# A change to a kernel

A Trainium2 kernel in raw Bass. Each change is traced through the code before it is run; then its result is given, and at the end why.

## The kernel

This version passes the check below. Parts that the changes do not touch are left out, as marked.

~~~python
from contextlib import ExitStack
import concourse.bass as bass
from concourse import mybir
F32 = mybir.dt.float32
BF16 = mybir.dt.bfloat16
I32 = mybir.dt.int32
U32 = mybir.dt.uint32
ALU = mybir.AluOpType
ACT = mybir.ActivationFunctionType
AX_X = mybir.AxisListType.X
P = 128
def vit_tower_kernel(nc, x_t, w_t, sw_t, w_cols, w3_t, bias_rows, w_qv, w_out, sel_t, keys, values,
                     pos, out):
    HALVES, _, T = x_t.shape
    SEQS, L, D = out.shape
    HID = w_t.shape[-1]
    HEADS, HD = 8, D // 8
    E = keys.shape[1]
    TILES = T // P
    GT = 4
    GROUPS = TILES // GT
    GTOK = GT * P
    GSEQ = GTOK // L
    GB = (3, 3, 2)
    BLOCKS = len(GB)
    BT = tuple(GT * n for n in GB)
    BTM = max(BT)
    LAST = tuple(sum(GB[:b + 1]) - 1 for b in range(BLOCKS))
    FIRST = tuple(GT * (LAST[b] + 1) - BT[b] for b in range(BLOCKS))
    assert LAST[-1] == GROUPS - 1
    SCH = tuple(-(-(2 * bt + E - 1) // GT) for bt in BT)
    CHUNKS = sum(SCH)
    COMBINE_AT = 20
    KR = 4
    assert LAST[-2] == GROUPS - 3
    HP = 32
    VW = HD + 1
    VROW = 3 * 2 * VW + 64
    assert L == 64 and D == 128 and HID == 128 and HALVES == 2
    EPS = 1e-5
    V_BANK = (6,) * (BLOCKS - 2) + (2, 3)
    N_BANK = (5,) * (BLOCKS - 2) + (1, 5)
    ROW_BANK, HID_BANK, Y_BANK = 0, 4, 2
    def x2_at(g):
        return 0 if g == GROUPS - 1 else 1
    def bank_of(g):
        return 6 if g == GROUPS - 1 else 7
    def block_chunk(n):
        b = 0
        while n >= SCH[b]:
            n -= SCH[b]
            b += 1
        return b, n
    def block_of(t):
        return max(b for b in range(BLOCKS) if t >= FIRST[b])
    xg_dram = [nc.dram_tensor(f"xg_rows{b}", [SCH[b] * GTOK, D], F32, kind="Internal").ap()
               for b in range(BLOCKS)]
    y_dram = [nc.dram_tensor(f"y_rows{b}", [SCH[b] * GTOK, D], F32, kind="Internal").ap()
               for b in range(BLOCKS)]
    with ExitStack() as ctx:
        def sb(name, shape, dt=F32):
            return ctx.enter_context(nc.sbuf_tensor(name, shape, dt))
        def sem(name):
            return ctx.enter_context(nc.semaphore(name))
        banks = [ctx.enter_context(nc.psum_tensor(f"bank{i}", [P, 512], F32)) for i in range(8)]
        keys_sb = sb("keys_sb", [P, E, HID])
        values_sb = sb("values_sb", [P, E, D])
        h = sb("h", [P, TILES, D])
        xn = sb("xn", [P, TILES, D])
        ident = sb("ident", [P, P])
        seq_ones = sb("seq_ones", [P, P])
        tri = sb("tri", [P, P], BF16)
        ones_bf = sb("ones_bf", [P, P], BF16)
        iota_e = sb("iota_e", [P, E])
        part_no = sb("part_no", [P, 1])
        onesE = sb("onesE", [P, E])
        half = sb("half", [P, 6])
        mhalf = sb("mhalf", [P, GT])
        zeros = sb("zeros", [P, GT * D])
        wn_t = sb("wn_t", [P, 2, 2, HID])
        swn_t = sb("swn_t", [P, 2, 2, HID])
        cols = sb("cols", [P, 10])
        f_abs = sb("f_abs", [P, 6])
        f_sgn = sb("f_sgn", [P, 6])
        eo_diag = sb("eo_diag", [P, 2, HID])
        ones_f = sb("ones_f", [P, P])
        tiny = sb("tiny", [P, 1])
        shift = sb("shift", [P, 2, GT])
        sb_eo = sb("sb_eo", [P, 2])
        bn_col = sb("bn_col", [P, 2])
        w3T = sb("w3T", [P, D])
        base = sb("base", [P, D])
        bias_b = sb("bias_b", [P, 2, D])
        wqv = sb("wqv", [P, 2 * D])
        wp2 = sb("wp2", [P, 2, D])
        selT = sb("selT", [P, E])
        hot = sb("hot", [P, 2, TILES, E], BF16)
        mask = sb("mask", [P, TILES, E], BF16)
        topw = sb("topw", [P, TILES, 2])
        pos_u = sb("pos_u", [P, 2, TILES], U32)
        etab = sb("etab", [1, BLOCKS, P], I32)
        bmaxsq = sb("bmaxsq", [P, TILES])
        seqmax = sb("seqmax", [TILES // 2, 3, 2])
        seqmax_b = sb("seqmax_b", [TILES // 2, P])
        XS = 2 * T
        arena_a = sb("arena_a", [P, XS])
        xT = arena_a[:, :].rearrange("p (f t) -> p f t", f=2)
        bT = arena_a[:, 0:2 * 2 * GTOK].rearrange("p (u f t) -> p u f t", u=2, f=2)
        probs = arena_a[:, 2 * 2 * GTOK:2 * 2 * GTOK + 4 * GTOK].rearrange("p (r t f j) -> p r t f j", r=4, t=GT, f=2)
        arena_b = sb("arena_b", [P, 10 * 1024 + 512])
        mish = arena_b[:, 0:2 * 4 * GTOK].rearrange("p (u k t) -> p u k t", u=2, k=4)
        XR = 6
        o = 8 * GTOK
        xg = arena_a[:, o:o + XR * GTOK].rearrange("p (u t d) -> p u t d", u=XR, t=GT)
        o += XR * GTOK
        xgT = arena_a[:, o:o + 2 * GTOK].rearrange("p (u t) -> p u t", u=2)
        assert o + 2 * GTOK <= XS
        keyc = sb("keyc", [P, KR, GT, HID])
        hexT = sb("hexT", [P, 2, GTOK])
        yb = sb("yb", [P, 2, GT, D])
        o = 0
        def part(n):
            nonlocal o
            o += n
            return arena_b[:, o - n:o]
        xnT = part(2 * GTOK).rearrange("p (u t) -> p u t", u=2)
        sq = part(GTOK)
        aT = part(2 * 2 * GTOK).rearrange("p (u f t) -> p u f t", u=2, f=2)
        o_sb = part(2 * GTOK).rearrange("p (u t b j d) -> p u t b j d", u=2, t=GT, b=2, j=4)
        o = 2 * 6 * GTOK
        vbd = part(2 * GT * 2 * VROW).rearrange("p (u t b v) -> p u t b v", u=2, t=GT, b=2)
        x2T = part(2 * GTOK).rearrange("p (u t) -> p u t", u=2)
        oT = x2T
        a_tok = sb("a_tok", [P, 2, GT, HEADS, HP])
        b_tok = sb("b_tok", [P, 2, GT, HEADS, HP])
        v8 = sb("v8", [P, 2, GT * HEADS])
        c8 = sb("c8", [P, 2, 3, GT * HEADS])
        rden = sb("rden", [P, 2, 2 * HEADS])
        stats = sb("stats", [P, GT, 6])
        mv = sb("mv", [P, 2, GT, 2])
        veps = sb("veps", [P, 2, GT])
        rstd = sb("rstd", [P, 2, GT])
        all_mv = sb("all_mv", [P, TILES, 2])
        sel = sb("sel", [P, 2, GT, E])
        minus_w = sb("minus_w", [P, GT, 2])
        m8 = sb("m8", [P, GT, 8])
        i8 = sb("i8", [P, GT, 8], U32)
        idxf = sb("idxf", [P, GT, 2])
        count_up = sb("count_up", [P, E], I32)
        units = sb("units", [P, E + 1], I32)
        first_unit = sb("first_unit", [P, E], BF16)
        begun = sb("begun", [P, E])
        prod = sb("prod", [P, 2, 2, BTM // 2, E])
        posf = sb("posf", [P, 2, 2, BTM // 2])
        ecol = sb("ecol", [P, 1])
        YR, OR = 8, 4
        yg = arena_a[:, 0:YR * 2 * D].rearrange("p (r k d) -> p r k d", r=YR, k=2)
        ob = arena_a[:, YR * 2 * D:(YR * 2 + OR * GT) * D].rearrange("p (u t d) -> p u t d", u=OR, t=GT)
        names = ("ld_small ld_w ld_rows ld_attn ld_exp ld_x0 ld_x1 ld_x2 ld_x3 ld_x4 ld_x5 ld_x6 ld_x7 "
                 "tok_zero zero_done c_pool c_dve s_prep s_ones s_bg s_abs s_powed s_diag s_eo_ps s_wn lin_ps "
                 "m_gate m_min m_exp m_square m_log m_rec m_gi m_u w3_ps h_done ln_stat "
                 "ln_mv ln_eps ln_rstd ln_shift ln_xn hb_done n2_ps bm_s bm_ps bm_dve xT_in_psum "
                 "xT_copied qv_in_psum q_copied q_squared v_copied q_norms q_rows_done seq_norm_ps "
                 "norm_products root_first scale_steps b_rows_done aT_in_psum aT_copied bT_in_psum bT_low_copied "
                 "bT_high_copied scores_ready probs_ready heads_in_psum sums_inverted heads_done oT_in_psum "
                 "oT_copied proj_in_psum h_added ln2_stat ln2_mv ln2_eps ln2_log ln2_rstd ln2_xn x2T_in_psum "
                 "x2T_copied logits_ready sel_exp sel_plus_one sel_sigmoid top_values top_indices "
                 "top_indices_f hot_done mask_done counts_ps first_units slots_ps route_steps slots_done "
                 "tile_expert_col tile_expert_ps tile_expert_done scat0 scat1 scat2 scat3 xg_l0 xg_l1 xg_l2 xg_l3 "
                 "rowsT_in_psum rowsT_copied keys_copied hidden_ps hidden_done y_in_psum y_copied y_st0 "
                 "y_st1 gat0 gat1 gat2 gat3 gat4 gat5 gat6 gat7 xg_l4 xg_l5 first_added result_done "
                 "out_st0 out_st1 out_st2 out_st3").split()
        S = {n: sem(n) for n in names}
        block = ctx.enter_context(nc.Block())
        @block.sync
        def _(sp):
            def patches(n):
                ts = slice(GTOK * n, GTOK * n + GTOK)
                sp.dma_start(xT[:, :, ts], x_t[:, :, ts].rearrange("f p t -> p f t")).then_inc(S[f"ld_x{n}"], 16)
            sp.dma_start(cols[:, :], w_cols).then_inc(S["ld_small"], 16)
            sp.dma_start(wn_t[:, :, :, :], w_t.rearrange("a f p o -> p a f o")).then_inc(S["ld_w"], 16)
            sp.dma_start(swn_t[:, :, :, :], sw_t.rearrange("a f p o -> p a f o")).then_inc(S["ld_w"], 16)
            patches(0)
            sp.dma_start(w3T[:, :], w3_t).then_inc(S["ld_rows"], 16)
            sp.dma_start(base[:, :], pos).then_inc(S["ld_rows"], 16)
            sp.dma_start(bias_b[:, :, :], bias_rows.partition_broadcast(P)).then_inc(S["ld_rows"], 16)
            for n in range(1, GROUPS):
                patches(n)
            sp.dma_start(wqv[:, :], w_qv).then_inc(S["ld_attn"], 16)
            sp.dma_start(selT[:, :], sel_t).then_inc(S["ld_attn"], 16)
            for b in range(2):
                sp.dma_start(wp2[L * b:L * b + L, :, :], w_out).then_inc(S["ld_attn"], 16)
            sp.dma_start(keys_sb[:, :, :], keys).then_inc(S["ld_exp"], 16)
            sp.dma_start(values_sb[:, :, :], values).then_inc(S["ld_exp"], 16)
            sp.wait_ge(S["c_dve"], 1)
            for b in range(BLOCKS):
                rows = xg_dram[b].rearrange("(c p t) d -> c p (t d)", p=P, t=GT)
                with sp.Fori(0, SCH[b]) as c:
                    sp.dma_start(rows[bass.ds(c, 1)].rearrange("a p x -> p (a x)"), zeros[:, :])\
                      .then_inc(S["zero_done"], 16)
            def load_chunk(n):
                b, c = block_chunk(n)
                if c == 0:
                    sp.wait_ge(S[f"scat{b}"], 2 * BT[b] * 16)
                if n >= XR:
                    sp.wait_ge(S["rowsT_in_psum"], n - XR + 1)
                sp.dma_start(xg[:, n % XR], xg_dram[b][c * GTOK:(c + 1) * GTOK, :].rearrange("(t p) d -> p t d", p=P))\
                  .then_inc(S[f"xg_l{n % XR}"], 16)
            def store_out(g):
                sp.wait_ge(S["result_done"], GT * (g + 1))
                sp.dma_start(out[g * GSEQ:(g + 1) * GSEQ].rearrange("(t b) l d -> (b l) t d", b=2), ob[:, g % OR])\
                  .then_inc(S[f"out_st{g % OR}"], 16)
            for n in range(CHUNKS):
                load_chunk(n)
            for g in range(GROUPS):
                store_out(g)
            for r in range(OR):
                sp.wait_ge(S[f"out_st{r}"], 16 * GROUPS // OR)
            sp.wait_ge(S["y_st0"], 16 * -(-CHUNKS // 2))
            sp.wait_ge(S["y_st1"], 16 * (CHUNKS // 2))
        @block.gpsimd
        def _(pool):
            pool.memset(ident[:, :], 0.0).then_inc(S["c_pool"], 1)
            pool.memset(ones_bf[:, :], 1.0).then_inc(S["c_pool"], 1)
            pool.memset(half[:, :], 0.5).then_inc(S["c_pool"], 1)
            pool.memset(mhalf[:, :], -0.5).then_inc(S["c_pool"], 1)
            pool.wait_ge(S["c_pool"], 4)
            pool.affine_select(out=ident[:, :], in_=ident[:, :], compare_op=ALU.not_equal, fill=1.0, base=0,
                               pattern=[[-1, P]], channel_multiplier=1).then_inc(S["c_pool"], 1)
            pool.affine_select(out=tri[:, :], in_=ones_bf[:, :], compare_op=ALU.is_gt, fill=0.0, base=0,
                               pattern=[[1, P]], channel_multiplier=-1).then_inc(S["c_pool"], 1)
            pool.iota(iota_e[:, :], pattern=[[1, E]], base=0, channel_multiplier=0,
                      allow_small_or_imprecise_dtypes=True).then_inc(S["c_pool"], 1)
            pool.iota(part_no[:, :], pattern=[[0, 1]], base=0, channel_multiplier=1,
                      allow_small_or_imprecise_dtypes=True).then_inc(S["c_pool"], 1)
            pool.memset(a_tok[:, :, :, :, :].rearrange("p u t h x -> p (u t h x)"), 0.0).then_inc(S["tok_zero"], 1)
            pool.wait_ge(S["s_abs"], 1)
            pool.tensor_tensor(f_abs[:, :], f_abs[:, :], half[:, 0:6], ALU.pow).then_inc(S["s_powed"], 1)
            def ln1_rstd(n):
                pool.wait_ge(S["ln_eps"], n + 1)
                pool.tensor_tensor(rstd[:, n % 2], veps[:, n % 2], mhalf[:, :], ALU.pow).then_inc(S["ln_rstd"], 1)
            def add_bproj(n):
                pool.wait_ge(S["ln_xn"], GT * (n + 1))
                ts = slice(GT * n, GT * n + GT)
                pool.tensor_tensor(h[:, ts], h[:, ts], bias_b[:, 1].unsqueeze(1).to_broadcast([P, GT, D]), ALU.add)\
                    .then_inc(S["hb_done"], 1)
            pool.wait_ge(S["s_wn"], 4)
            pool.memset(b_tok[:, :, :, :, :].rearrange("p u t h x -> p (u t h x)"), 0.0).then_inc(S["tok_zero"], 1)
            pool.wait_ge(S["tok_zero"], 2)
            pool.memset(a_tok[:, :, :, :, HD + 1:HD + 2].rearrange("p u t h x -> p (u t h) x"), 1.0)\
                .then_inc(S["tok_zero"], 1)
            pool.memset(vbd.rearrange("p u t b v -> p (u t b v)"), 0.0).then_inc(S["s_bg"], 1)
            for u in range(2):
                for b in range(2):
                    r = slice(L * b, L * b + L)
                    pool.wait_ge(S["s_bg"], 1 + 2 * u + b)
                    pool.memset(vbd[r, u, :, b, 0:HEADS * VW].rearrange("p t (h v) -> p t h v", v=VW)[:, :, :, HD:VW],
                                1.0).then_inc(S["s_bg"], 1)
            pool.wait_ge(S["s_bg"], 5)
            for n in range(GROUPS):
                ln1_rstd(n)
                if n >= 1:
                    add_bproj(n - 1)
            add_bproj(GROUPS - 1)
            def scatter(b, t, k):
                pool.indirect_dma_start(
                    xg_dram[b], bass.IndirectOffsetOnAxis(ap=pos_u[:, k, t:t + 1], axis=0),
                    xn[:, t, :], None).then_inc(S[f"scat{b}"], 16)
            def gather(t, k):
                pool.indirect_dma_start(
                    yg[:, t % YR, k, :], None,
                    y_dram[block_of(t)], bass.IndirectOffsetOnAxis(ap=pos_u[:, k, t:t + 1], axis=0))\
                    .then_inc(S[f"gat{t % YR}"], 16)
            pool.wait_ge(S["zero_done"], 16 * CHUNKS)
            for b in range(BLOCKS):
                for w in range(2):
                    pool.wait_ge(S["slots_done"], 2 * b + w + 1)
                    at = FIRST[b] + w * BT[b] // 2
                    for t in range(at, at + BT[b] // 2):
                        for k in range(2):
                            scatter(b, t, k)
            for t in range(TILES):
                if t in FIRST:
                    n = sum(SCH[:block_of(t) + 1])
                    pool.wait_ge(S["y_st0"], 16 * -(-n // 2))
                    pool.wait_ge(S["y_st1"], 16 * (n // 2))
                if t >= YR:
                    pool.wait_ge(S["result_done"], t - YR + 1)
                gather(t, 0)
                gather(t, 1)
        @block.scalar
        def _(act):
            def gate_in(n):
                u = n % 2
                act.wait_ge(S["lin_ps"], 2 * n + 1)
                if n >= 2:
                    act.wait_ge(S["m_gi"], n - 1)
                    act.wait_ge(S["m_min"], n - 1)
                act.activation(mish[:, u, 0], banks[2 + 2 * u][:, :], ACT.Identity, bias=bn_col[:, 0:1])\
                   .then_inc(S["m_gate"], 1)
            def gate_exp(n):
                u = n % 2
                act.wait_ge(S["m_min"], n + 1)
                act.activation(mish[:, u, 2], mish[:, u, 2], ACT.Exp).then_inc(S["m_exp"], 1)
            def gate_square(n):
                u = n % 2
                act.wait_ge(S["m_exp"], n + 1)
                act.activation(mish[:, u, 2], mish[:, u, 2], ACT.Square, bias=ones_f[:, 0:1]).then_inc(S["m_square"], 1)
            def gate_log(n):
                u = n % 2
                act.wait_ge(S["m_square"], n + 1)
                act.activation(mish[:, u, 2], mish[:, u, 2], ACT.Ln, bias=ones_f[:, 0:1]).then_inc(S["m_log"], 1)
            def gate_recip(n):
                u = n % 2
                act.wait_ge(S["m_log"], n + 1)
                act.activation(mish[:, u, 2], mish[:, u, 2], ACT.Exp, scale=-1.0).then_inc(S["m_rec"], 1)
            def ln1_apply(n):
                act.wait_ge(S["ln_shift"], n + 1)
                for t in range(GT):
                    act.activation(xn[:, GT * n + t], h[:, GT * n + t], ACT.Identity, bias=shift[:, n % 2, t:t + 1],
                                   scale=rstd[:, n % 2, t:t + 1]).then_inc(S["ln_xn"], 1)
            act.preload_act_table_set("natural_log_exp_and_others")
            act.wait_ge(S["c_pool"], 8)
            act.wait_ge(S["s_prep"], 5)
            for a in range(2):
                act.activation(eo_diag[:, a], ident[:, :], ACT.Copy, scale=f_abs[:, a:a + 1]).then_inc(S["s_diag"], 1)
            act.wait_ge(S["s_ones"], 3)
            act.wait_ge(S["s_wn"], 5)
            for n in range(GROUPS + 1):
                if n < GROUPS:
                    gate_in(n)
                if n >= 1:
                    gate_log(n - 1)
                if n < GROUPS:
                    gate_exp(n)
                if n >= 1:
# ... lines 337 to 341 left out
            def e_xT(g):
                act.wait_ge(S["xT_in_psum"], g + 1)
                if g >= 2:
                    act.wait_ge(S["qv_in_psum"], GT * (g - 1))
                act.activation(xnT[:, g % 2], banks[0][:, :], ACT.Copy).then_inc(S["xT_copied"], 1)
            def qv_half(q):
                return banks[1 + q][:, :].rearrange("p (t a h d) -> p t a h d", t=2, a=2, h=HEADS)
            def e_sq(g, q):
                if g >= 1:
                    act.wait_ge(S["q_norms"], g)
                act.wait_ge(S["qv_in_psum"], GT * g + 2 * q + 2)
                act.activation(sq[:, 256 * q:256 * q + 256].rearrange("p (t x) -> p t x", t=2),
                               qv_half(q)[:, :, 0].rearrange("p t h d -> p t (h d)"), ACT.Square).then_inc(S["q_squared"], 1)
            def e_q(g, q):
                if g == 0 and q == 0:
                    act.wait_ge(S["tok_zero"], 3)
                if g >= 2:
                    act.wait_ge(S["aT_in_psum"], 2 * (g - 1))
                    act.wait_ge(S["b_rows_done"], 3 * (g - 1))
                act.activation(a_tok[:, g % 2, 2 * q:2 * q + 2, :, 0:HD], qv_half(q)[:, :, 0], ACT.Copy)\
                   .then_inc(S["q_copied"], 1)
            def e_v(g, q):
                if g == 0 and q == 0:
                    act.wait_ge(S["s_bg"], 5)
                if g >= 2:
                    act.wait_ge(S["heads_in_psum"], 2 * (g - 1))
                for b in range(2):
                    r = slice(L * b, L * b + L)
                    act.activation(
                        vbd[r, g % 2, 2 * q:2 * q + 2, b, 0:HEADS * VW]
                        .rearrange("p t (h v) -> p t h v", v=VW)[:, :, :, 0:HD],
                        qv_half(q)[r, :, 1], ACT.Copy).then_inc(S["v_copied"], 1)
            def e_a(g):
                u = g % 2
                act.wait_ge(S["norm_products"], g + 1)
                act.activation(c8[:, u, 1], c8[:, u, 0], ACT.Ln, bias=tiny[:, 0:1]).then_inc(S["root_first"], 1)
                act.wait_ge(S["root_first"], 2 * g + 1)
                act.activation(c8[:, u, 1], c8[:, u, 1], ACT.Exp, scale=0.5).then_inc(S["root_first"], 1)
            def e_exp(g, r):
                act.wait_ge(S["scores_ready"], 2 * g + r // 2 + 1)
                if g >= 1:
                    act.wait_ge(S["heads_in_psum"], 2 * (g - 1) + r // 2 + 1)
                act.activation(probs[:, r].rearrange("p t f j -> p (t f j)"), banks[3 + r][:, :], ACT.Exp)\
                   .then_inc(S["probs_ready"], 1)
            def e_aT(g, f):
                act.wait_ge(S["aT_in_psum"], 2 * g + f + 1)
                if g >= 2:
                    act.wait_ge(S["scores_ready"], 2 * (g - 1))
                act.activation(aT[:, g % 2, f], banks[1 + f][:, :], ACT.Copy).then_inc(S["aT_copied"], 1)
            def e_bT(g):
                act.wait_ge(S["bT_in_psum"], 2 * g + 2)
                if g >= 2:
                    act.wait_ge(S["scores_ready"], 2 * (g - 1))
                act.activation(bT[:, g % 2, 1], banks[1][:, :], ACT.Copy).then_inc(S["bT_high_copied"], 1)
            def e_rstd2(g):
                act.wait_ge(S["ln2_eps"], g + 1)
                if g >= 2:
                    act.wait_ge(S["ln2_xn"], GT * (g - 1))
                act.activation(rstd[:, g % 2], veps[:, g % 2], ACT.Ln).then_inc(S["ln2_log"], 1)
                act.wait_ge(S["ln2_log"], g + 1)
                act.activation(rstd[:, g % 2], rstd[:, g % 2], ACT.Exp, scale=-0.5).then_inc(S["ln2_rstd"], 1)
            def e_oT(g):
                act.wait_ge(S["oT_in_psum"], g + 1)
                act.activation(oT[:, 0], banks[bank_of(g)][:, :], ACT.Copy).then_inc(S["oT_copied"], 1)
            def e_x2(g):
                act.wait_ge(S["x2T_in_psum"], g + 1)
                act.activation(x2T[:, x2_at(g)], banks[bank_of(g)][:, :], ACT.Copy).then_inc(S["x2T_copied"], 1)
            def e_sel(g):
                act.wait_ge(S["logits_ready"], g + 1)
                if g >= 1:
                    act.wait_ge(S["sel_plus_one"], g)
                act.activation(sel[:, 0].rearrange("p t e -> p (t e)"), banks[bank_of(g)][:, 0:GT * E], ACT.Exp, scale=-1.0)\
                   .then_inc(S["sel_exp"], 1)
# ... lines 415 to 458 left out
            def f_xT(n):
                act.wait_ge(S["rowsT_in_psum"], n + 1)
                if n >= 2:
                    act.wait_ge(S["hidden_ps"], n - 1)
                act.activation(xgT[:, n % 2], banks[ROW_BANK][:, :], ACT.Copy).then_inc(S["rowsT_copied"], 1)
            def f_h(n):
                act.wait_ge(S["hidden_ps"], n + 1)
                if n >= 2:
                    act.wait_ge(S["y_in_psum"], n - 1)
                act.activation(hexT[:, n % 2], banks[HID_BANK][:, :], ACT.Relu).then_inc(S["hidden_done"], 1)
            def f_y(n):
                act.wait_ge(S["y_in_psum"], n + 1)
                if n >= 2:
                    act.wait_ge(S[f"y_st{n % 2}"], 16 * (n // 2))
                act.activation(yb[:, n % 2].rearrange("p t d -> p (t d)"), banks[Y_BANK][:, :], ACT.Copy)\
                   .then_inc(S["y_copied"], 1)
            def store_chunk(n):
                b, c = block_chunk(n)
                act.wait_ge(S["y_copied"], n + 1)
                act.dma_start(y_dram[b][c * GTOK:(c + 1) * GTOK, :].rearrange("(t p) d -> p t d", p=P), yb[:, n % 2])\
                   .then_inc(S[f"y_st{n % 2}"], 16)
            G = GROUPS - 1
# ... lines 481 to 510 left out
            store_chunk(4)
            for n in range(5, CHUNKS):
                f_h(n)
                if n + 1 < CHUNKS:
                    f_xT(n + 1)
                f_y(n)
                store_chunk(n)
        @block.vector
        def _(dve):
# ... lines 520 to 530 left out
            dve.scalar_tensor_tensor(out=f_abs[:, :], in0=cols[:, 4:10], scalar=-1.0, in1=cols[:, 4:10],
                                     op0=ALU.mult, op1=ALU.max).then_inc(S["s_abs"], 1)
            dve.tensor_scalar(f_sgn[:, :], cols[:, 4:10], 0.0, None, ALU.is_lt).then_inc(S["s_prep"], 1)
            dve.wait_ge(S["s_prep"], 3)
# ... lines 535 to 554 left out
            def gate_min(n):
                u = n % 2
                dve.wait_ge(S["m_gate"], n + 1)
                if n >= 2:
                    dve.wait_ge(S["m_u"], n - 1)
                dve.tensor_scalar(mish[:, u, 2], mish[:, u, 0], 20.0, None, ALU.min).then_inc(S["m_min"], 1)
            def gate_inner(n):
                u = n % 2
                dve.wait_ge(S["lin_ps"], 2 * n + 2)
                if n == 0:
                    dve.wait_ge(S["s_wn"], 5)
                if n >= 2:
                    dve.wait_ge(S["m_u"], n - 1)
                dve.scalar_tensor_tensor(out=mish[:, u, 1], in0=banks[3 + 2 * u][:, :], scalar=bn_col[:, 1:2],
                                         in1=mish[:, u, 0], op0=ALU.add, op1=ALU.mult).then_inc(S["m_gi"], 1)
            def gate_out(n):
                u = n % 2
                dve.wait_ge(S["m_rec"], n + 1)
                dve.wait_ge(S["m_gi"], n + 1)
                if n >= 2:
                    dve.wait_ge(S["w3_ps"], n - 1)
                dve.scalar_tensor_tensor(out=mish[:, u, 3], in0=mish[:, u, 2], scalar=0.5, in1=mish[:, u, 1],
                                         op0=ALU.subtract, op1=ALU.mult).then_inc(S["m_u"], 1)
            def ln1_add(n):
                u = n % 2
                ts = slice(GT * n, GT * n + GT)
                if n == 0:
                    dve.wait_ge(S["s_wn"], 6)
                dve.wait_ge(S["w3_ps"], n + 1)
                dve.scalar_tensor_tensor(out=h[:, ts], in0=banks[6 + u][:, :].rearrange("p (t d) -> p t d", t=GT),
                                         scalar=-2.0, in1=base[:, :].unsqueeze(1).to_broadcast([P, GT, D]),
                                         op0=ALU.mult, op1=ALU.add).then_inc(S["h_done"], 1)
# ... lines 587 to 600 left out
            def ln1_shift(n):
                u = n % 2
                dve.wait_ge(S["ln_rstd"], n + 1)
                if n >= 2:
                    dve.wait_ge(S["ln_xn"], GT * (n - 1))
                dve.scalar_tensor_tensor(out=shift[:, u],
                                         in0=all_mv[:, GT * n:GT * n + GT, 0:1].rearrange("p t a -> p (t a)"),
                                         scalar=-1.0, in1=rstd[:, u], op0=ALU.mult, op1=ALU.mult)\
                   .then_inc(S["ln_shift"], 1)
            def seq_norms(i):
                v, ve, vr = (seqmax[:, k] for k in range(3))
                dve.wait_ge(S["n2_ps"], i + 1)
                dve.tensor_reduce(v, banks[(1, 7)[i]][0:TILES // 2, 0:P].rearrange("p (b l) -> p b l", b=2), AX_X, ALU.max)\
                   .then_inc(S["bm_s"], 1)
                dve.wait_ge(S["bm_s"], 4 * i + 1)
# ... lines 616 to 619 left out
                dve.scalar_tensor_tensor(out=seqmax_b[:, :].rearrange("p (b l) -> p b l", b=2),
                                         in0=v.unsqueeze(2).to_broadcast([TILES // 2, 2, L]), scalar=float(D),
                                         in1=vr.unsqueeze(2).to_broadcast([TILES // 2, 2, L]),
                                         op0=ALU.mult, op1=ALU.mult).then_inc(S["bm_s"], 1)
            def seq_norms_out(i):
                dve.wait_ge(S["bm_ps"], i + 1)
                dve.tensor_copy(bmaxsq[:, TILES // 2 * i:TILES // 2 * (i + 1)], banks[(1, 7)[i]][:, P:P + TILES // 2])\
                   .then_inc(S["bm_dve"], 1)
            def d_v(g):
                u = g % 2
                dve.wait_ge(S["q_squared"], 2 * g + 2)
                if g >= 2:
                    dve.wait_ge(S["seq_norm_ps"], g - 1)
                dve.tensor_reduce(v8[:, u], sq[:, :].rearrange("p (x d) -> p x d", d=HD), AX_X, ALU.add)\
                   .then_inc(S["q_norms"], 1)
                dve.wait_ge(S["q_norms"], g + 1)
                if g >= 2:
                    dve.wait_ge(S["aT_in_psum"], 2 * (g - 1))
                dve.tensor_copy(a_tok[:, u, :, :, HD:HD + 1].rearrange("p t h x -> p (t h) x"),
                                v8[:, u].unsqueeze(2)).then_inc(S["q_rows_done"], 1)
# ... lines 640 to 656 left out
            def d_cx(g):
                u = g % 2
                dve.wait_ge(S["seq_norm_ps"], g + 1)
                if g % (GROUPS // 2) == 0:
                    dve.wait_ge(S["bm_dve"], g // (GROUPS // 2) + 1)
                dve.tensor_tensor(c8[:, u, 0].rearrange("p (t h) -> p t h", t=GT),
                                  banks[0][:, 0:GT * HEADS].rearrange("p (t h) -> p t h", t=GT),
                                  bmaxsq[:, GT * g:GT * g + GT].unsqueeze(2).to_broadcast([P, GT, HEADS]),
                                  ALU.mult).then_inc(S["norm_products"], 1)
# ... lines 666 to 685 left out
            def d_bT(g):
                dve.wait_ge(S["bT_in_psum"], 2 * g + 1)
                if g >= 2:
                    dve.wait_ge(S["scores_ready"], 2 * (g - 1))
                dve.tensor_copy(bT[:, g % 2, 0], banks[0][:, :]).then_inc(S["bT_low_copied"], 1)
            def d_o(g, p):
                dve.wait_ge(S["heads_in_psum"], 2 * g + p + 1)
                src = banks[3 + 2 * p][:, 0:2 * HEADS * VW].rearrange("p (x v) -> p x v", v=VW)
                dve.reciprocal(rden[:, p], src[:, :, HD]).then_inc(S["sums_inverted"], 1)
                dve.wait_ge(S["sums_inverted"], 2 * g + p + 1)
                if g >= 2:
                    dve.wait_ge(S["oT_in_psum"], g - 1)
                dve.tensor_tensor(o_sb.rearrange("p u t b (f q) d -> p u (t b f) q d", f=2)[:, g % 2, :, p, :],
                                  src[:, :, 0:HD],
                                  rden[:, p].unsqueeze(2).to_broadcast([P, 2 * HEADS, HD]), ALU.mult)\
                   .then_inc(S["heads_done"], 1)
# ... lines 702 to 717 left out
            def d_ln2_apply(g):
                dve.wait_ge(S["ln2_rstd"], g + 1)
                for t in range(GT):
                    dve.tensor_scalar(xn[:, GT * g + t], h[:, GT * g + t], mv[:, g % 2, t, 0:1],
                                      rstd[:, g % 2, t:t + 1], ALU.subtract, ALU.mult).then_inc(S["ln2_xn"], 1)
            def d_top(g):
# ... lines 724 to 726 left out
                for t in range(GT):
                    dve.max(m8[:, t], sel[:, 1, t]).then_inc(S["top_values"], 1)
                dve.wait_ge(S["top_values"], GT * (g + 1))
                for t in range(GT):
                    dve.max_index(i8[:, t], m8[:, t], sel[:, 1, t]).then_inc(S["top_indices"], 1)
                dve.reciprocal(minus_w[:, :, :], m8[:, :, 0:2]).then_inc(S["sel_sigmoid"], 1)
                dve.wait_ge(S["sel_sigmoid"], g + 1)
                ts = slice(GT * g, GT * g + GT)
                dve.tensor_scalar(topw[:, ts], minus_w[:, :, :], -1.0, None, ALU.mult).then_inc(S["hot_done"], 1)
                dve.wait_ge(S["top_indices"], GT * (g + 1))
                dve.tensor_copy(idxf[:, :, :], i8[:, :, 0:2]).then_inc(S["top_indices_f"], 1)
                dve.wait_ge(S["top_indices_f"], g + 1)
                dve.tensor_tensor(hot[:, :, ts, :], iota_e[:, :].unsqueeze(1).unsqueeze(1).to_broadcast([P, 2, GT, E]),
                                  idxf[:, :, :].rearrange("p t k -> p k t").unsqueeze(3).to_broadcast([P, 2, GT, E]),
                                  ALU.is_equal).then_inc(S["hot_done"], 1)
                dve.wait_ge(S["hot_done"], 2 * (g + 1))
                dve.tensor_tensor(mask[:, ts, :], hot[:, 0, ts, :], hot[:, 1, ts, :], ALU.add).then_inc(S["mask_done"], 1)
            rd = [0]
            def step(ins):
                rd[0] += 1
                ins.then_inc(S["route_steps"], 1)
                dve.wait_ge(S["route_steps"], rd[0])
            def d_route_units(b):
                n_ps = banks[N_BANK[b]]
                dve.wait_ge(S["counts_ps"], b + 1)
                step(dve.tensor_scalar(count_up[:, :], n_ps[:, 0:E], float(P - 1), None, ALU.add))
                step(dve.tensor_scalar(units[:, 1:E + 1], count_up[:, :], 7, None, ALU.logical_shift_right))
                dve.tensor_tensor_scan(first_unit[:, :], onesE[:, :], units[:, 0:E], 0.0, ALU.mult, ALU.add)\
                   .then_inc(S["first_units"], 1)
                dve.wait_ge(S["first_units"], b + 1)
                step(dve.tensor_scalar(begun[:, :], first_unit[:, :], part_no[:, 0:1], None, ALU.is_le))
                dve.tensor_reduce(ecol[:, :], begun[:, :], AX_X, ALU.add).then_inc(S["tile_expert_col"], 1)
            def d_route_slots(b):
                hb = BT[b] // 2
                dve.wait_ge(S["slots_ps"], b + 1)
                for w in range(2):
                    ts = slice(FIRST[b] + w * hb, FIRST[b] + w * hb + hb)
                    first = banks[V_BANK[b]][:, E * w * hb:E * (w + 1) * hb].rearrange("p (t e) -> p t e", e=E)
                    step(dve.tensor_tensor(prod[:, w, :, 0:hb, :], hot[:, :, ts, :],
                                           first.unsqueeze(1).to_broadcast([P, 2, hb, E]), ALU.mult))
                    step(dve.tensor_reduce(posf[:, w, :, 0:hb], prod[:, w, :, 0:hb, :], AX_X, ALU.add))
                    dve.tensor_copy(pos_u[:, :, ts], posf[:, w, :, 0:hb]).then_inc(S["slots_done"], 1)
            def d_etab(b):
                n_ps = banks[N_BANK[b]]
                dve.wait_ge(S["tile_expert_ps"], b + 1)
                dve.tensor_scalar(etab[0:1, b, :], n_ps[0:1, P:2 * P], -1.0, None, ALU.add)\
                   .then_inc(S["tile_expert_done"], 1)
            def key_copy(n):
                b, c = block_chunk(n)
                if n == 0:
                    dve.wait_ge(S["ld_exp"], 32)
                if n >= KR:
                    dve.wait_ge(S["hidden_ps"], n - KR + 1)
                _, experts = nc.values_load_multi_w_load_instructions(
                    etab[0:1, b, c * GT:c * GT + GT], engines=[mybir.EngineType.DVE], min_val=0, max_val=E - 1,
                    skip_runtime_bounds_check_because="1 to E of the E experts begin at or before a unit, and d_etab takes one off")
                for t, e in enumerate(experts):
                    dve.tensor_copy(keyc[:, n % KR, t:t + 1, :], keys_sb[:, bass.ds(e, 1), :]).then_inc(S["keys_copied"], 1)
            d_v(0)
            d_cx(0)
            ln1_shift(GROUPS - 1)
            d_cc(0)
            d_bT(0)
            for g in range(GROUPS - 1):
                nxt, old = True, g >= 1
                if g - 2 in LAST:
                    b = LAST.index(g - 2)
                    d_route_units(b)
                    d_route_slots(b)
                    d_etab(b)
                if g >= GROUPS - 3:
                    key_copy(g - GROUPS + 3)
                if old:
                    d_ln2(g - 1)
                if nxt:
                    d_v(g + 1)
                if old:
                    d_ln2_apply(g - 1)
                if nxt:
                    d_cx(g + 1)
                d_o(g, 0)
                if nxt:
                    d_cc(g + 1)
                d_o(g, 1)
                if nxt:
                    d_bT(g + 1)
                if old:
                    d_top(g - 1)
                if g == 0:
                    seq_norms(1)
                    seq_norms_out(1)
            def combine(t):
                g = t // GT
                dve.wait_ge(S[f"gat{t % YR}"], 32 * (t // YR + 1))
                if t % GT == 0 and g >= OR:
                    dve.wait_ge(S[f"out_st{g % OR}"], 16 * (g // OR))
                dve.scalar_tensor_tensor(out=h[:, t], in0=yg[:, t % YR, 0], scalar=topw[:, t, 0:1], in1=h[:, t],
                                         op0=ALU.mult, op1=ALU.add).then_inc(S["first_added"], 1)
                dve.wait_ge(S["first_added"], t + 1)
                dve.scalar_tensor_tensor(out=ob[:, g % OR, t % GT], in0=yg[:, t % YR, 1], scalar=topw[:, t, 1:2],
                                         in1=h[:, t], op0=ALU.mult, op1=ALU.add).then_inc(S["result_done"], 1)
            G = GROUPS - 1
            d_o(G, 0)
            d_route_units(BLOCKS - 2)
            d_o(G, 1)
            d_route_slots(BLOCKS - 2)
            d_etab(BLOCKS - 2)
            d_ln2(G - 1)
            key_copy(2)
            d_ln2(G)
            d_ln2_apply(G - 1)
            d_ln2_apply(G)
            key_copy(3)
            d_top(G - 1)
            d_top(G)
            key_copy(4)
            d_route_units(BLOCKS - 1)
            d_route_slots(BLOCKS - 1)
            d_etab(BLOCKS - 1)
            for n in range(5, CHUNKS):
                key_copy(n)
                if n >= COMBINE_AT:
                    combine(n - COMBINE_AT)
            for t in range(CHUNKS - COMBINE_AT, TILES):
                combine(t)
        @block.tensor
        def _(pe):
            def linear(n):
                u = n % 2
                pe.wait_ge(S[f"ld_x{n}"], 16)
                for a in range(2):
                    if n >= 2:
                        pe.wait_ge(S["m_gate" if a == 0 else "m_gi"], n - 1)
                    for f in range(2):
                        mm = pe.matmul(banks[2 + 2 * u + a][:, :], wn_t[:, a, f, :],
                                       xT[:, f, GTOK * n:GTOK * n + GTOK], start=(f == 0), stop=(f == 1))
                    mm.then_inc(S["lin_ps"], 1)
            def embed(n):
                u = n % 2
                pe.wait_ge(S["m_u"], n + 1)
                if n >= 2:
                    pe.wait_ge(S["h_done"], n - 1)
                for t in range(GT):
                    mm = pe.matmul(banks[6 + u][:, D * t:D * t + D], mish[:, u, 3, P * t:P * t + P], w3T[:, :],
                                   start=True, stop=True)
                mm.then_inc(S["w3_ps"], 1)
            pe.wait_ge(S["c_pool"], 8)
            pe.wait_ge(S["s_ones"], 5)
            pe.wait_ge(S["s_diag"], 2)
            pe.matmul(banks[7][:, 0:2 * HID], ones_f[:, :], eo_diag[:, :, :].rearrange("p a o -> p (a o)"),
                      start=True, stop=True).then_inc(S["s_eo_ps"], 1)
            pe.wait_ge(S["s_wn"], 4)
            def t_x(g):
                pe.wait_ge(S["ln_xn"], GT * (g + 1))
                if g >= 1:
                    pe.wait_ge(S["bT_low_copied"], g)
                for t in range(GT):
                    mm = pe.transpose(banks[0][:, P * t:P * t + P], xn[:, GT * g + t], ident[:, :])
                mm.then_inc(S["xT_in_psum"], 1)
            def t_qv(g):
                pe.wait_ge(S["xT_copied"], g + 1)
                pe.wait_ge(S["ld_attn"], 16 * 4)
                if g >= 1:
                    pe.wait_ge(S["bT_high_copied"], g)
                    pe.wait_ge(S["aT_copied"], 2 * g)
                for t in range(GT):
                    pe.matmul(banks[1 + t // 2][:, 256 * (t % 2):256 * (t % 2) + 256], xnT[:, g % 2, P * t:P * t + P],
                              wqv[:, :], start=True, stop=True)\
                      .then_inc(S["qv_in_psum"], 1)
            def t_a2(g):
                pe.wait_ge(S["q_norms"], g + 1)
                pe.wait_ge(S["xT_copied"], g + 1)
                pe.matmul(banks[0][:, 0:GT * HEADS], seq_ones[:, :], v8[:, g % 2], start=True, stop=True)\
                  .then_inc(S["seq_norm_ps"], 1)
            def t_at(g, f):
                pe.wait_ge(S["q_rows_done"], g + 1)
                pe.wait_ge(S["q_copied"], 2 * (g + 1))
                pe.wait_ge(S["v_copied"], GT * g + 2 * f + 2)
                for t in range(GT):
                    mm = pe.transpose(banks[1 + f][:, P * t:P * t + P],
                                      a_tok[:, g % 2, t, 4 * f:4 * f + 4, :].rearrange("p h x -> p (h x)"),
                                      ident[:, :])
                mm.then_inc(S["aT_in_psum"], 1)
            def t_bt(g, f):
                pe.wait_ge(S["b_rows_done"], 3 * (g + 1))
                pe.wait_ge(S["aT_copied"], 2 * g + 1)
                for t in range(GT):
                    mm = pe.transpose(banks[f][:, P * t:P * t + P],
                                      b_tok[:, g % 2, t, 4 * f:4 * f + 4, :].rearrange("p h x -> p (h x)"),
                                      ident[:, :])
                mm.then_inc(S["bT_in_psum"], 1)
            def t_s(g, p):
                if p == 0:
                    pe.wait_ge(S["bT_low_copied"], g + 1)
                    pe.wait_ge(S["bT_high_copied"], g + 1)
                    pe.wait_ge(S["aT_copied"], 2 * (g + 1))
                if g >= 1:
                    pe.wait_ge(S["heads_done"], 2 * (g - 1) + p + 1)
                    pe.wait_ge(S["probs_ready"], 4 * (g - 1) + 2 * p + 2)
                if g - 2 in LAST and p == 1 and g < GROUPS - 1:
                    b = LAST.index(g - 2)
                    pe.wait_ge(S["slots_done"], 2 * (b + 1))
                    pe.wait_ge(S["tile_expert_done"], b + 1)
                for t in range(GT):
                    for f in range(2):
                        for r in (2 * p, 2 * p + 1):
                            for b in range(2):
                                rows, ts = slice(HP * r, HP * r + HP), slice(P * t + L * b, P * t + L * b + L)
                                c = P * t + L * f
                                mm = pe.matmul(banks[3 + r][L * b:L * b + L, c:c + L], aT[rows, g % 2, f, ts],
                                               bT[rows, g % 2, f, ts], start=True, stop=True)
                mm.then_inc(S["scores_ready"], 1)
            def t_o(g, p):
                pe.wait_ge(S["probs_ready"], 4 * g + 2 * p + 2)
                if p == 0:
                    pe.wait_ge(S["v_copied"], GT * (g + 1))
                o_ps = banks[3 + 2 * p][:, 0:2 * HEADS * VW].rearrange("p (t b f v) -> p t b f v", t=GT, b=2, f=2)
                for t in range(GT):
                    for f in range(2):
                        for k in range(2):
                            v = VW * (4 * f + 2 * p + k)
                            mm = pe.matmul(o_ps[L * k:L * k + L, t, :, f, :], probs[:, 2 * p + k, t, f, :],
                                           vbd[:, g % 2, t, :, v:v + VW], start=True, stop=True)
                mm.then_inc(S["heads_in_psum"], 1)
            def t_ot(g):
                if g == 0:
                    pe.wait_ge(S["bm_dve"], 2)
                pe.wait_ge(S["heads_done"], 2 * (g + 1))
                if g == GROUPS - 1:
                    pe.wait_ge(S["probs_ready"], 4 * GROUPS)
                elif g >= 1:
                    pe.wait_ge(S["sel_exp"], g)
                for t in range(GT):
                    mm = pe.transpose(banks[bank_of(g)][:, P * t:P * t + P],
                                      o_sb[:, g % 2, t].rearrange("p b j d -> p (b j d)"), ident[:, :])
                mm.then_inc(S["oT_in_psum"], 1)
            def t_y(g):
                pe.wait_ge(S["oT_copied"], g + 1)
                for t in range(GT):
                    for k in range(2):
                        for b in range(2):
                            r = slice(L * b, L * b + L)
                            c = P * t + L * k
                            mm = pe.matmul(banks[bank_of(g)][r, D * t:D * t + D], oT[r, 0, c:c + L], wp2[r, k, :],
                                           start=(k == 0), stop=(k == 1))
                mm.then_inc(S["proj_in_psum"], 1)
            def t_x2(g):
                pe.wait_ge(S["ln2_xn"], GT * (g + 1))
                for t in range(GT):
                    mm = pe.transpose(banks[bank_of(g)][:, P * t:P * t + P], xn[:, GT * g + t], ident[:, :])
                mm.then_inc(S["x2T_in_psum"], 1)
            def t_l(g):
                pe.wait_ge(S["x2T_copied"], g + 1)
                for t in range(GT):
                    mm = pe.matmul(banks[bank_of(g)][:, E * t:E * t + E], x2T[:, x2_at(g), P * t:P * t + P], selT[:, :],
                                   start=True, stop=True)
                mm.then_inc(S["logits_ready"], 1)
            def t_count(b):
                g = LAST[b]
                pe.wait_ge(S["mask_done"], g + 1)
                if b == BLOCKS - 2:
                    pe.wait_ge(S["bT_high_copied"], GROUPS)
                else:
                    pe.wait_ge(S["heads_done"], 2 * min(g + 2, GROUPS))
                n_ps = banks[N_BANK[b]]
                for i in range(BT[b]):
                    mm = pe.matmul(n_ps[:, 0:E], ones_bf[:, :], mask[:, FIRST[b] + i, :],
                                   start=(i == 0), stop=(i == BT[b] - 1))
                mm.then_inc(S["counts_ps"], 1)
            def t_before(b):
                g, bt = LAST[b], BT[b]
                if b == BLOCKS - 2:
                    pe.wait_ge(S["aT_copied"], 2 * GROUPS)
                elif b == BLOCKS - 1:
                    pe.wait_ge(S["heads_done"], 2 * GROUPS)
                else:
                    pe.wait_ge(S["probs_ready"], 4 * (g + 2))
                pe.matmul(banks[V_BANK[b]][:, 0:E * bt], tri[:, :],
# ... lines 1005 to 1009 left out
            def t_first(b):
                pe.wait_ge(S["first_units"], b + 1)
                pe.matmul(banks[V_BANK[b]][:, 0:E * BT[b]].rearrange("p (t e) -> p t e", e=E), ones_bf[:, :],
                          first_unit[:, :].unsqueeze(1).to_broadcast([P, BT[b], E]), start=False, stop=True)\
                  .then_inc(S["slots_ps"], 1)
            def t_row(b):
                n_ps = banks[N_BANK[b]]
                pe.wait_ge(S["tile_expert_col"], b + 1)
                pe.matmul(n_ps[0:1, P:2 * P], ecol[:, 0:1], ident[:, :], start=True, stop=True)\
                  .then_inc(S["tile_expert_ps"], 1)
            def t_n2(i):
                pe.wait_ge(S["ln_mv"], TILES // 2 * (i + 1))
                pe.transpose(banks[(1, 7)[i]][0:TILES // 2, 0:P],
                             all_mv[:, TILES // 2 * i:TILES // 2 * (i + 1), 1:2].rearrange("p t a -> p (t a)"), ident[:, :])\
                  .then_inc(S["n2_ps"], 1)
            def t_bm(i):
                pe.wait_ge(S["bm_s"], 4 * (i + 1))
                pe.transpose(banks[(1, 7)[i]][:, P:P + TILES // 2], seqmax_b[:, :], ident[0:TILES // 2, 0:TILES // 2])\
                  .then_inc(S["bm_ps"], 1)
            for n in range(GROUPS + 2):
# ... lines 1030 to 1047 left out
            for g in range(GROUPS - 1):
# ... lines 1049 to 1053 left out
                if g - 2 in LAST:
                    t_count(LAST.index(g - 2))
                    t_before(LAST.index(g - 2))
                t_s(g, 0)
                if g - 2 in LAST:
                    t_first(LAST.index(g - 2))
                    t_row(LAST.index(g - 2))
                if old:
                    t_y(g - 1)
# ... lines 1063 to 1083 left out
            def f_tp(n):
                pe.wait_ge(S[f"xg_l{n % XR}"], 16 * (n // XR + 1))
                if n == 0:
                    pe.wait_ge(S["bT_low_copied"], GROUPS)
                else:
                    pe.wait_ge(S["rowsT_copied"], n)
                for t in range(GT):
                    mm = pe.transpose(banks[ROW_BANK][:, P * t:P * t + P], xg[:, n % XR, t], ident[:, :])
                mm.then_inc(S["rowsT_in_psum"], 1)
            def f_m1(n):
                pe.wait_ge(S["rowsT_copied"], n + 1)
                pe.wait_ge(S["keys_copied"], GT * (n + 1))
                if n == 0:
                    pe.wait_ge(S["probs_ready"], 4 * (GROUPS - 1) + 2)
                else:
                    pe.wait_ge(S["hidden_done"], n)
                for t in range(GT):
                    mm = pe.matmul(banks[HID_BANK][:, P * t:P * t + P], keyc[:, n % KR, t], xgT[:, n % 2, P * t:P * t + P],
                                   start=True, stop=True)
                mm.then_inc(S["hidden_ps"], 1)
            def f_m2(n):
# ... lines 1105 to 1107 left out
                _, experts = nc.values_load_multi_w_load_instructions(
                    etab[0:1, b, c * GT:c * GT + GT], engines=[mybir.EngineType.PE], min_val=0, max_val=E - 1,
                    skip_runtime_bounds_check_because="1 to E of the E experts begin at or before a unit, and d_etab takes one off")
                pe.wait_ge(S["hidden_done"], n + 1)
                if n == 0:
                    pe.wait_ge(S["ld_exp"], 32)
                    pe.wait_ge(S["slots_done"], 2 * (BLOCKS - 1))
                else:
                    pe.wait_ge(S["y_copied"], n)
                for t, e in enumerate(experts):
# ... lines 1118 to 1121 left out
            G = GROUPS - 1
# ... lines 1123 to 1126 left out
            t_o(G, 0)
            t_count(BLOCKS - 2)
            t_before(BLOCKS - 2)
            t_first(BLOCKS - 2)
            t_o(G, 1)
            t_row(BLOCKS - 2)
            t_y(G - 1)
            f_m1(0)
# ... lines 1135 to 1150 left out
            f_m2(3)
            t_count(BLOCKS - 1)
            t_before(BLOCKS - 1)
            f_m1(4)
            t_first(BLOCKS - 1)
            t_row(BLOCKS - 1)
            f_tp(5)
            f_m2(4)
            for n in range(5, CHUNKS):
                f_m1(n)
                if n + 1 < CHUNKS:
                    f_tp(n + 1)
                f_m2(n)
def kernel(**inputs):
# ... lines 1165 to 1174 left out
    def layer(n, what):
        return a[f"tok_W{n}_{what}"].T.reshape(halves, part, -1)
# ... lines 1177 to 1193 left out
    }
    at = np.arange(tokens, dtype=np.float32)[:, None]
    div = np.exp(np.arange(0, emb, 2, dtype=np.float32) * np.float32(-np.log(10000.0) / emb))
    ang = (at * div).astype(np.float32)
    code = np.stack([np.sin(ang), np.cos(ang)], axis=-1).reshape(tokens, emb).astype(np.float32)
    arrays["position_code"] = np.concatenate([code, code], axis=0)
    arrays = {k: np.ascontiguousarray(v) for k, v in arrays.items()}
    nc = bacc.Bacc("TRN2", target_bir_lowering=False, num_devices=1)
    args = [nc.dram_tensor(k, v.shape, mybir.dt.from_np(v.dtype), kind="ExternalInput").ap()
            for k, v in arrays.items()]
    args.append(nc.dram_tensor("tokens_out", (seqs, tokens, emb), F32, kind="ExternalOutput").ap())
# ... lines 1205 to 1208 left out
~~~

## The check

Each version is built for the chip and then run in the instruction-level simulator with its race detector on. The run must end, and the outputs must be finite and agree with the reference within bounds. A version can fail by a data race, a semaphore race, a deadlock, NaN or inf, wrong values, a read of memory that it has not written, or a refusal by the build. The simulator fills memory that was never written with NaN and refuses most reads of bytes that still belong to an earlier tile. The race detector takes semaphore waits and drains, with what follows from them, as order. Queue order serves between TensorE's matmuls and transposes, except in the row-tile case below; on another engine it does not order a compute instruction's write after an earlier compute instruction's read, whatever the distance. It also counts as data races, when nothing orders them, two engines on one PSUM bank and 32-partition quadrant, reads included; two matmuls from different row tiles of one tiling mode into one bank and quadrant; and two Pool instructions in which different Q7 cores both read or both write the same 16 partitions, the cores being counted from each operand's start partition. A wait on an engine's compute instruction covers its earlier compute instructions. Most reads of SBUF or PSUM bytes last written under another tensor's name are refused, padding included.

## Change 1, to the kernel above

~~~diff
--- before.py
+++ after.py
@@ -21,7 +21,7 @@
     GROUPS = TILES // GT
     GTOK = GT * P
     GSEQ = GTOK // L
-    GB = (3, 3, 2)
+    GB = (2, 2, 2, 2)
     BLOCKS = len(GB)
     BT = tuple(GT * n for n in GB)
     BTM = max(BT)
@@ -30,8 +30,13 @@
     assert LAST[-1] == GROUPS - 1
     SCH = tuple(-(-(2 * bt + E - 1) // GT) for bt in BT)
     CHUNKS = sum(SCH)
-    COMBINE_AT = 20
     KR = 4
+    COMBINE_AT = 18
+    combine_after = []
+    for b in range(BLOCKS):
+        for t in range(BT[b]):
+            at = max(COMBINE_AT, sum(SCH[:b + 1]) + 2)
+            combine_after.append(max(at, combine_after[-1] + 1) if combine_after else at)
     assert LAST[-2] == GROUPS - 3
     HP = 32
     VW = HD + 1
@@ -212,8 +217,12 @@
                   .then_inc(S[f"out_st{g % OR}"], 16)
             for n in range(CHUNKS):
                 load_chunk(n)
+                for g in range(GROUPS):
+                    if n == combine_after[GT * g + GT - 1] + 4:
+                        store_out(g)
             for g in range(GROUPS):
-                store_out(g)
+                if combine_after[GT * g + GT - 1] + 4 >= CHUNKS:
+                    store_out(g)
             for r in range(OR):
                 sp.wait_ge(S[f"out_st{r}"], 16 * GROUPS // OR)
             sp.wait_ge(S["y_st0"], 16 * -(-CHUNKS // 2))
@@ -845,10 +854,11 @@
             d_etab(BLOCKS - 1)
             for n in range(5, CHUNKS):
                 key_copy(n)
-                if n >= COMBINE_AT:
-                    combine(n - COMBINE_AT)
-            for t in range(CHUNKS - COMBINE_AT, TILES):
-                combine(t)
+                if n in combine_after:
+                    combine(combine_after.index(n))
+            for t in range(TILES):
+                if combine_after[t] >= CHUNKS:
+                    combine(t)
         @block.tensor
         def _(pe):
             def linear(n):
~~~

### Trace

1. The hunks in order.
 - `GB = (2, 2, 2, 2)` sets BLOCKS, BT, FIRST, LAST, SCH, the `xg_dram`/`y_dram` lists, `etab`, `prod`, `posf`, V_BANK, N_BANK and the `scat{b}` names.
 - `COMBINE_AT` becomes 18 and `combine_after` gives each tile a chunk number.
 - SP places some `store_out(g)` calls among the loads (`ob`, `result_done`, `out_st`).
 - DVE calls `combine` by `combine_after` (`yg`, `h`, `ob`, `gat`).

2. Derived numbers. `ld_x0..ld_x7` gives GROUPS = 8, so TILES = 32. BT = (8,8,8,8), LAST = (1,3,5,7), FIRST = (0,8,16,24). `LAST[-1] == 7` and `LAST[-2] == 5 == GROUPS - 3`, so both asserts hold. E is not printed. E = 16 gives SCH = ceil(31/4) = 8 each and CHUNKS = 32; E = 8 gives 6 each and 24. V_BANK = (6,6,2,3) and N_BANK = (5,5,1,5) have four entries. The name list holds `scat0 scat1 scat2 scat3`, so no `S[...]` lookup misses.

3. Is each block routed exactly once? `g - 2 in LAST` inside `range(GROUPS - 1)` fires at g = 3 (b = 0) and g = 5 (b = 1) on both DVE and PE. Blocks 2 and 3 are the explicit `BLOCKS - 2` and `BLOCKS - 1` calls. The second in-loop block is new.

4. Are its inputs ready, and can it stall? At g = 3, `t_count(0)` waits `mask_done` ≥ 2, from `d_top(1)` in DVE's trip g = 2, and `heads_done` ≥ 2·min(3,8) = 6, from `d_o(2,1)` in that trip. At g = 5 the values are 4 and 10, met in trip g = 4. DVE then waits for `slots_ps`, which comes after `t_s(5, 0)`; that needs `bT_low_copied` 6, issued by DVE in trip 4, plus ACT copies. No printed wait reaches a later DVE instruction. Part of `t_before` and PE's lines 1049 to 1053 are left out.

5. Banks in the middle blocks. Bank 5 holds group g-1's p = 1 scores and heads; the `heads_done` wait covers the last reader. Bank 6 holds scores r = 3; `probs_ready` ≥ 4·(LAST+2), 12 and 20, covers ACT's reads. The next writers, in `t_s(g, 1)`, wait for `slots_done` 2(b+1) and `tile_expert_done` b+1 under the same `g - 2 in LAST` test, so both trips are guarded. `t_s(g, 0)` between `t_before` and `t_first` touches banks 3 and 4 only, so the accumulation in bank 6 survives.

6. Single buffers reused by block 1: can DVE overwrite `first_unit` or `ecol` while PE still reads block 0's? Writing follows `counts_ps` ≥ 2, and that matmul comes after `t_first(0)` and `t_row(0)` on PE, so the wait covers them. `count_up`, `units` and `prod` are ordered by `step`. `posf[:, 1]` is read by a copy with no direct DVE wait, but block 1's first `step` waits on a later DVE instruction and covers it.

7. `etab` on DVE: `key_copy` has no wait on `tile_expert_done`. `key_copy(0)` at g = 5 reads block 0's row, written at g = 3, with many waits on later DVE instructions between. `d_etab(1)` just before it writes another row. `d_etab(3)` is the last; block 3's first chunk is 24 (18 for E = 8). `key_copy(9)` waits `hidden_ps` ≥ 6, and `f_m1(5)` waited for `keys_copied` from `key_copy(5)`, later than `d_etab(3)`. That chain orders the read. PE's own `etab` wait in `f_m2` is in left-out lines.

8. Bank 2 serves as V_BANK[2] and Y_BANK. `f_m2(0)` waits `slots_done` ≥ 2·(BLOCKS-1) = 6, exactly blocks 0 to 2. The constant follows BLOCKS.

9. Scatter and load. Each block scatters 16 DMAs, 256 counts, matching `2 * BT[b] * 16`. `zero_done` needs 16·CHUNKS, and the Fori trips sum to CHUNKS. At most 2·8+E-1 units of 128 rows fit in SCH·4 units. Earlier scattering means earlier loads into `arena_a` from 4096 on; its previous use is `xT`, read by `linear`. `scat0` descends from `slots_done`, hence from `slots_ps`, later on PE than every `linear`. `bT` and `probs` end at 4096.

10. `combine_after`, E = 16. Block 0: max(18, 10) gives 18..25. Block 1: max(18, 18) continues 26..33. Block 2 starts at 34 and block 3 at 42. Values strictly increase, so `index(n)` is unique and tiles run in order. n = 18..31 takes tiles 0..13; the tail takes 14..31. For E = 8, n = 18..23 takes tiles 0..5 and the tail the rest. Every tile is combined once.

11. Does DVE stall PE inside a combine? `combine(0)` follows `key_copy(18)` and needs gather 0, which needs y stores of chunks 0..7. Those need keys only to chunk 7, already issued. For tile 8 at n = 26, stores 0..15 are needed, again behind. The `sum(SCH[:b+1]) + 2` floor keeps this true for a larger E. Gather t ≥ 8 waits `result_done` ≥ t-7, an earlier tile.

12. Does an early store block SP's loads in a cycle? E = 16: group 0 ends at 21, so `store_out(0)` follows load 25 and waits `result_done` ≥ 4. `combine(3)` follows `key_copy(21)`, which needs `hidden_ps` ≥ 18, chunk 17. `store_out(1)` follows load 29 and waits for 8; `key_copy(25)` needs chunk 21. Both lie behind issued loads. Group 2 gives 29+4 = 33 ≥ 32, so it falls in the tail. The two conditions split at CHUNKS, so each group is stored once, in order. With E = 8 group 0 gives 25 ≥ 24, all in the tail.

13. Ring `ob`: the first tile of group 4 waits `out_st0` ≥ 16, and its store is reached before SP needs group 4's result. `out_st` ends at 32 each, matching the final waits. The two stores on one semaphore are separated by that combine wait.

14. Gathers start after 8 chunks (E = 16) where the old block had 10. Do they hit live `bT` (0:2048)? `y_st0` ≥ 64 follows `f_y`, from `f_m2`, which PE issues after `t_s(G)` and `t_o(G)`. The same order protects `probs` from `ob`. The pair `y_st0`/`y_st1` stays unambiguous since `f_y(n)` waits for the store of n-2.

15. Space: `etab` gains 512 B per partition; `prod` drops 32·E B and `posf` 32 B. Growth is at most a few hundred bytes, so no sum is needed. The reshaped operands (hb = 4 with BTM//2 = 4) fit, and E·8 columns is less than the old E·12, within the one bank per matmul that the Trainium skill's PSUM page requires.

16. Weighing: no fault met. The riskiest new access is block 1's reuse of banks 5 and 6 and `first_unit` at g = 5, closed by the `heads_done` and `probs_ready` waits of step 5, `pe.wait_ge(S["slots_done"], 2 * (b + 1))`, `pe.wait_ge(S["tile_expert_done"], b + 1)` and `dve.wait_ge(S["counts_ps"], b + 1)`. Next is SP's early `store_out`, closed by the `+ 4` spacing. The forecast is a pass, with the remaining doubt in the left-out lines.

Verdict before the run: it passes the check (chance of passing: 87 in 100).

### Result

The version passed the check. It also gave the right result on a Trainium2 chip.

## Why change 1 passed

A near version deadlocked:

~~~text
DeadlockException: Deadlock detected!
simulate(): machine quiescent with 5 timeline(s) still parked — deadlock:
  Core 0: DVE waits for PL, PL waits for ACT, ACT waits for PE, PE waits for DVE.
  The program has branches, so an instruction said to be still to come may never run.
  Core 0: DVE is stuck at I-4147 (EventSemaphore, just before kernel.py:823): gat0 (Sem216) is 64 and must be >= 96. PL I-613 (DMACopy, kernel.py:270) would add 16, but comes 2 instructions after I-610, where PL is stuck; 3 more instructions would add to it.
[cut]
~~~

From that version to this one:

~~~diff
--- before.py
+++ after.py
@@ -31,6 +31,11 @@
     SCH = tuple(-(-(2 * bt + E - 1) // GT) for bt in BT)
     CHUNKS = sum(SCH)
+    KR = 4
     COMBINE_AT = 18
-    KR = 4
+    combine_after = []
+    for b in range(BLOCKS):
+        for t in range(BT[b]):
+            at = max(COMBINE_AT, sum(SCH[:b + 1]) + 2)
+            combine_after.append(max(at, combine_after[-1] + 1) if combine_after else at)
     assert LAST[-2] == GROUPS - 3
     HP = 32
@@ -213,6 +218,10 @@
             for n in range(CHUNKS):
                 load_chunk(n)
+                for g in range(GROUPS):
+                    if n == combine_after[GT * g + GT - 1] + 4:
+                        store_out(g)
             for g in range(GROUPS):
-                store_out(g)
+                if combine_after[GT * g + GT - 1] + 4 >= CHUNKS:
+                    store_out(g)
             for r in range(OR):
                 sp.wait_ge(S[f"out_st{r}"], 16 * GROUPS // OR)
@@ -846,8 +855,9 @@
             for n in range(5, CHUNKS):
                 key_copy(n)
-                if n >= COMBINE_AT:
-                    combine(n - COMBINE_AT)
-            for t in range(CHUNKS - COMBINE_AT, TILES):
-                combine(t)
+                if n in combine_after:
+                    combine(combine_after.index(n))
+            for t in range(TILES):
+                if combine_after[t] >= CHUNKS:
+                    combine(t)
         @block.tensor
         def _(pe):
~~~

The riskiest place is a `combine` issued before its block's expert rows can exist. DVE then parks on `gat`, while PE needs keys that only a later `key_copy` supplies. `at = max(COMBINE_AT, sum(SCH[:b + 1]) + 2)` keeps every combine behind all of its block's key copies.

The near version used `combine(n - COMBINE_AT)`. Its message, gat0 at 64 with 96 needed, fits tile 16, the first of block 2, at n = 34. E is unprinted. An in-loop stop there, with tile 8 already past at n = 26, fits E = 32, SCH = 12 and CHUNKS = 48 (inferred). Pool then needs 36 stored chunks. Chunk 35 needs `keys_copied` 144, but `key_copy(34)` leaves 140. That is the cycle DVE, PL, ACT, PE. Now tile 16 comes at n = 38.

The early `store_out` likely matters too. `combine(16)` waits for `out_st0`, and with every store after load 47, SP would need `rowsT_in_psum` 42, beyond the keys issued by n = 38 (not run separately). Here `store_out(0)` follows load 25. The rule comes from the code's waits and in-order queues, and the message confirms the cycle.

The trace in hindsight. The forecast was right. Step 11 decided it: the `+ 2` floor keeps the needed key copies ahead of each combine, also for larger E. Steps 12 and 13 covered the early stores and the `ob` ring. Steps 2, 7, 10, 11, 12 and 14 worked with guessed E values. At E = 16 the floor changes nothing; at the inferred 32, the combines run 18 to 33, then 38 to 45, and block 3 falls in the tail. Step 4 rested partly on the left-out part of `t_before` and nearby PE lines, step 7 on those of `f_m2`; the pass settles those doubts for the simulator, and the chip run gave the right result.

To carry over. When per-block consumers are interleaved with a producer loop on one in-order engine, check for each block that all its producer instructions on that engine precede the first consumer's wait, and that the output stores freeing the ring are not queued behind loads that need later producers.
